# MoE phase: data-dependent number of slot turns, read from the routing table by every engine

A Trainium2 kernel in raw Bass, reviewed for correctness before it was run.

## The reference

~~~python
import numpy as np
import jax
import jax.numpy as jnp
def _softmax(x, axis=-1):
    return jax.nn.softmax(x, axis=axis)
def _gelu(x):
    return jax.nn.gelu(x, approximate=True)
def _silu(x):
    return jax.nn.silu(x)
def _sigmoid(x):
    return jax.nn.sigmoid(x)
def _layernorm(x, axis=-1, eps=1e-05):
    m = jnp.mean(x, axis=axis, keepdims=True)
    v = jnp.var(x, axis=axis, keepdims=True)
    return (x - m) / jnp.sqrt(v + eps)
def _scatter_add(tgt, idx, src, axis=0):
    return tgt.at[idx].add(src)
def _segment_sum(src, seg, n):
    return jax.ops.segment_sum(src, seg, n)
kernel_name = 'mk_adj_ffn_d1_adj_r2_43191f'
def setup_inputs(seed: int=0):
    np.random.seed(seed)
    _w = jnp.asarray
    def _rec_inputs():
        import jax
        import jax.numpy as jnp
        _gk = jax.random.key(seed)
        x = 7.22e-05 + 1 * jax.random.normal(jax.random.fold_in(_gk, 1), (2048, 256), jnp.float32)
        _a = jax.random.bernoulli(jax.random.fold_in(_gk, 2), 0.000976562, (2048, 2048))
        _a = jnp.logical_or(_a, jnp.eye(2048, dtype=bool))
        _af = _a.astype(jnp.float32)
        _af = _af * jax.random.uniform(jax.random.fold_in(_gk, 3), (2048, 2048), jnp.float32, 0.05, 1)
        adj = _af
        return (x, adj)
    x, adj = _rec_inputs()
    def _L0_gnn_setup():
        import jax, jax.numpy as jnp
        import numpy as np
        N = 8192
        F_IN = 256
        F_OUT = 256
        key = jax.random.key(seed)
        k = jax.random.split(key, 6)
        h = jax.random.normal(k[0], (N, F_IN), dtype=jnp.float32)
        adj = jax.random.uniform(k[1], (N, N), dtype=jnp.float32)
        W_neigh = jax.random.normal(k[2], (F_OUT, F_IN), dtype=jnp.float32) * (1.0 / np.sqrt(F_IN))
        b_neigh = jax.random.normal(k[3], (F_OUT,), dtype=jnp.float32) * 0.01
        W_self = jax.random.normal(k[4], (F_OUT, F_IN), dtype=jnp.float32) * (1.0 / np.sqrt(F_IN))
        b_self = jax.random.normal(k[5], (F_OUT,), dtype=jnp.float32) * 0.01
        return {'h': h, 'adj': adj, 'W_neigh': W_neigh, 'b_neigh': b_neigh, 'W_self': W_self, 'b_self': b_self}
    _L0_gnn_all = _L0_gnn_setup()
    _L0_gnn_in = {k: v for k, v in _L0_gnn_all.items() if k in ('W_neigh', 'b_neigh', 'W_self', 'b_self')}
    del _L0_gnn_all
    def _L0_ffn_setup():
        import jax, jax.numpy as jnp
        import numpy as np
        D_MODEL = 256
        N_EXPERTS = 8
        D_FF = 1024
        TOP_K = 2
        B, S = (2, 1024)
        key = jax.random.key(seed)
        ks = jax.random.split(key, 4)
        init = lambda k, shape, fan_in: jax.random.normal(k, shape, jnp.float32) / np.float32(np.sqrt(fan_in))
        return {'x': jax.random.normal(ks[0], (B, S, D_MODEL), jnp.float32), 'Wg': init(ks[1], (D_MODEL, N_EXPERTS), D_MODEL), 'bg': jnp.zeros((N_EXPERTS,), jnp.float32), 'W1': init(ks[2], (N_EXPERTS, D_MODEL, D_FF), D_MODEL), 'b1': jnp.zeros((N_EXPERTS, D_FF), jnp.float32), 'W2': init(ks[3], (N_EXPERTS, D_FF, D_MODEL), D_FF), 'b2': jnp.zeros((N_EXPERTS, D_MODEL), jnp.float32)}
    _L0_ffn_all = _L0_ffn_setup()
    _L0_ffn_in = {k: v for k, v in _L0_ffn_all.items() if k in ('Wg', 'bg', 'W1', 'b1', 'W2', 'b2')}
    del _L0_ffn_all
    return {'x': x, 'adj': adj, 'L0_gnn_W_neigh': _L0_gnn_in['W_neigh'], 'L0_gnn_b_neigh': _L0_gnn_in['b_neigh'], 'L0_gnn_W_self': _L0_gnn_in['W_self'], 'L0_gnn_b_self': _L0_gnn_in['b_self'], 'L0_ffn_Wg': _L0_ffn_in['Wg'], 'L0_ffn_bg': _L0_ffn_in['bg'], 'L0_ffn_W1': _L0_ffn_in['W1'], 'L0_ffn_b1': _L0_ffn_in['b1'], 'L0_ffn_W2': _L0_ffn_in['W2'], 'L0_ffn_b2': _L0_ffn_in['b2']}
def reference(x, adj, L0_gnn_W_neigh, L0_gnn_b_neigh, L0_gnn_W_self, L0_gnn_b_self, L0_ffn_Wg, L0_ffn_bg, L0_ffn_W1, L0_ffn_b1, L0_ffn_W2, L0_ffn_b2):
    import jax
    import jax.numpy as jnp
    def _L0_gnn_ref(h, adj, W_neigh, b_neigh, W_self, b_self):
        import jax, jax.numpy as jnp
        import numpy as np
        N = 8192
        F_IN = 256
        F_OUT = 256
        deg = jnp.sum(adj, axis=1, keepdims=True) + 1e-05
        adj_norm = adj / deg
        h_neigh = adj_norm @ h
        out = h_neigh @ W_neigh.T + b_neigh + h @ W_self.T + b_self
        return jax.nn.relu(out)
    def _L0_ffn_ref(x, Wg, bg, W1, b1, W2, b2):
        import jax, jax.numpy as jnp
        import numpy as np
        D_MODEL = 256
        N_EXPERTS = 8
        D_FF = 1024
        TOP_K = 2
        B, S = (2, 1024)
        b, s, d = x.shape
        xt = x.reshape(-1, d)
        logits = xt @ Wg + bg
        probs = jax.nn.softmax(logits, axis=-1)
        top_p, top_i = jax.lax.top_k(probs, TOP_K)
        top_p = top_p / top_p.sum(axis=-1, keepdims=True)
        T = xt.shape[0]
        combine = jnp.zeros((T, N_EXPERTS), x.dtype).at[jnp.arange(T)[:, None], top_i].add(top_p)
        h = jax.nn.relu(jnp.einsum('td,edf->etf', xt, W1) + b1[:, None, :])
        y = jnp.einsum('etf,efd->etd', h, W2) + b2[:, None, :]
        out = jnp.einsum('te,etd->td', combine, y)
        return out.reshape(b, s, d)
    x = x + _L0_gnn_ref(_layernorm(x, axis=-1), adj, L0_gnn_W_neigh, L0_gnn_b_neigh, L0_gnn_W_self, L0_gnn_b_self)
    x = x + _L0_ffn_ref(_layernorm(x, axis=-1)[None], L0_ffn_Wg, L0_ffn_bg, L0_ffn_W1, L0_ffn_b1, L0_ffn_W2, L0_ffn_b2)[0]
    return x
_drawn_inputs = setup_inputs
def setup_inputs(seed=0):
    import zlib
    import numpy as np
    out = dict(_drawn_inputs(seed))
    spreads = {'L0_ffn_bg': (0.0, 0.1), 'L0_ffn_b1': (0.0, 0.1), 'L0_ffn_b2': (0.0, 0.1)}
    factors = {'L0_gnn_b_neigh': 3.613, 'L0_gnn_b_self': 3.109}
    for name, (base, spread) in spreads.items():
        noise = np.random.default_rng([zlib.crc32(name.encode()), seed]).standard_normal(out[name].shape)
        drawn = base * np.exp(spread * noise) if base else spread * noise
        out[name] = jnp.asarray(drawn.astype(out[name].dtype))
    for name, factor in factors.items():
        out[name] = (out[name] * factor).astype(out[name].dtype)
    return out
~~~

## The kernel before

This version passed the check below.

Parts that the change does not touch are left out, as marked.

~~~python
from contextlib import ExitStack
import concourse.bass as bass
from concourse import mybir
F32 = mybir.dt.float32
F32R = mybir.dt.float32r
BF16 = mybir.dt.bfloat16
I32 = mybir.dt.int32
U32 = mybir.dt.uint32
ALU = mybir.AluOpType
ACT = mybir.ActivationFunctionType
AX = mybir.AxisListType
Rows = bass.IndirectOffsetOnAxis
P = 128
EPS = 1e-5
TOPK = 2
SLOT = 2 * P
NOWHERE = 1 << 20
def gnn_moe_kernel(nc, x, adj_t, wn_t, ws_t, b_neigh, b_self, wg, bg, w12, b1_t, b2, out):
    N, D = x.shape
    E, F = b1_t.shape[0], b1_t.shape[1] * b1_t.shape[2]
    T = N // P
    DC = D // P
    FC = F // P
    G1 = D + 2
    HALF = N // 2
    WW = DC * F + FC * D
    WCH = WW // 4
    SLOTS = (TOPK * N + E * SLOT - 1) // SLOT
    NS = SLOTS + 1
    PAIR_ROWS = E * N + SLOT
    assert T % 2 == 0 and SLOTS % 2 == 1 and DC == 2 and FC % 2 == 0 and WCH == F
    z_rows = nc.dram_tensor("z_rows", (N, D), F32, kind="Internal").ap()
    pairs = nc.dram_tensor("pairs", (PAIR_ROWS, 4), F32, kind="Internal").ap()
    with ExitStack() as ctx:
        def sb(name, shape, dt=F32):
            return ctx.enter_context(nc.sbuf_tensor(name, shape, dt))
        def sem(name):
            return ctx.enter_context(nc.semaphore(name))
        def sems(name, n=2):
            return [sem(f"{name}{j}") for j in range(n)]
        ident = sb("ident", [P, P])
        upper = sb("upper", [P, P], BF16)
        ones = sb("ones", [P, P], BF16)
        iota_e = sb("iota_e", [P, E])
        tokens = sb("tokens", [P, T], I32)
        wg_sb = sb("wg_sb", [P, DC, E])
        bg_sb = sb("bg_sb", [P, E])
        bias_n = sb("bias_n", [P, D])
# ... lines 49 to 74 left out
        warm = sb("warm", [P, 2])
        slot_i = sb("slot_i", [P, 2, TOPK], I32)
        pair = sb("pair", [P, 2, TOPK, 4])
        fill = sb("fill", [P, PAIR_ROWS // P, 4])
        thr = sb("thr", [1, 8])
        tri = sb("tri", [1, E, E])
        iota_s = sb("iota_s", [1, NS])
        tb8 = sb("tb8", [1, 2, E, E])
        cnt = sb("cnt", [1, 3, E])
        ge = sb("ge", [1, 2, NS, E])
        tab_f = sb("tab_f", [1, 4, NS])
        tab = sb("tab", [1, 2, NS], I32)
        w_raw = sb("w_raw", [P, 2, WW])
        b1_sb = sb("b1_sb", [P, 2, FC])
        b2_sb = sb("b2_sb", [P, 2, D])
        slot_pair = sb("slot_pair", [P, 2, 2, 4])
        kept = sb("kept", [P, 2, 2], I32)
        zg = sb("zg", [P, 2, 2, D])
        h_raw = sb("h_raw", [P, 2, 2 * SLOT])
        h_hi = sb("h_hi", [P, FC, SLOT], F32R)
        h_lo = sb("h_lo", [P, FC, SLOT], F32R)
        ex = sb("ex", [P, 2, 2])
        den = sb("den", [P, 2])
# ... lines 98 to 110 left out
        bank = [ctx.enter_context(nc.psum_tensor(f"bank{j}", [P, 512], F32)) for j in range(8)]
# ... lines 112 to 136 left out
        w_in, b_in, pair_in = sems("w_in"), sems("b_in"), sems("pair_in")
        w_hi_ready, w_lo_ready = sem("w_hi_ready"), sem("w_lo_ready")
        z_got = [sems(f"z_got{b}_") for b in range(2)]
        zt_ps, zt_hi_ready, zt_lo_ready = sem("zt_ps"), sem("zt_hi_ready"), sem("zt_lo_ready")
        hid_ps, hid_relu, hid_hi, hid_lo = sem("hid_ps"), sem("hid_relu"), sem("hid_hi"), sem("hid_lo")
        ex_ready, coef_step = sem("ex_ready"), sem("coef_step")
        y_ps, y_biased, y_ready = sem("y_ps"), sem("y_biased"), sem("y_ready")
        y_added = sems("y_added")
        idx_kept = sem("idx_kept")
        passed = {e: sem(f"passed_{e}") for e in ("sp", "pool", "dve")}
        NQ = FC // 2
        RELUS = [2 + 6 * (q // 2) + 4 * (q % 2) for q in range(NQ)]
        CHOICE = 4
        LN2 = 8
        def settle(eng, name):
            eng.sem_inc(passed[name], 1)
        with nc.Block() as block:
            @block.sync
            def _(sp):
                x_v = x.rearrange("(t p) d -> p t d", p=P)
                for j in range(4):
                    sp.dma_start(x_sb[:, 4 * j:4 * j + 4, :], x_v[:, 4 * j:4 * j + 4, :]).then_inc(x_in[j], 16)
                sp.dma_start(gw_raw[:, :, 0:D], wn_t.rearrange("(c p) f -> p c f", p=P)).then_inc(gw_in, 16)
                sp.dma_start(gw_raw[:, :, D:2 * D], ws_t.rearrange("(c p) f -> p c f", p=P)).then_inc(gw_in, 16)
                sp.dma_start(bias_n[:], b_neigh[None, :].to_broadcast([P, D])).then_inc(bias_in, 16)
                sp.dma_start(bias_s[:], b_self[None, :].to_broadcast([P, D])).then_inc(bias_in, 16)
                sp.dma_start(wg_sb[:], wg.rearrange("(c p) e -> p c e", p=P)).then_inc(bias_in, 16)
                sp.dma_start(bg_sb[:], bg[None, :].to_broadcast([P, E])).then_inc(bias_in, 16)
                for b in range(2):
                    sp.dma_start(adj_raw[:, b, :], adj_t[b]).then_inc(adj_in[b], 16)
# ... lines 167 to 169 left out
                sp.dma_start(b1_sb[:, 0, :], b1_t[0]).then_inc(b_in[0], 16)
                sp.dma_start(b2_sb[:, 0, :], b2[0:1, :].to_broadcast([P, D])).then_inc(b_in[0], 16)
                for b in range(2):
                    sp.wait_ge(adj_lo, 2 * b + 2)
# ... lines 174 to 183 left out
                for i in range(T - 4, T):
                    store(i, i % 2)
                def load_pairs(b, at):
                    rows = pairs[bass.ds(at, SLOT), :].rearrange("(j p) w -> p j w", p=P)
                    sp.dma_start(slot_pair[:, b, :, :], rows).then_inc(pair_in[b], 16)
                def first_row(s):
                    return sp.value_load(tab[0:1, 1, bass.ds(s, 1)], min_val=0, max_val=E * N)
                def expert(s):
                    return sp.value_load(tab[0:1, 0, bass.ds(s, 1)], min_val=0, max_val=E - 1)
                def load_weights(b, e):
                    sp.dma_start(w_raw[:, b, :], w12[bass.ds(e, 1)].rearrange("a p n -> (a p) n")).then_inc(w_in[b], 16)
                def hold(s, value):
                    sp.wait_ge(s, value)
                    settle(sp, "sp")
                def ahead(s, b, two=True):
                    if two:
                        hold(w_lo_ready, 4 * s + 4)
                        load_weights(b, expert(s + 2))
                        hold(zt_ps, s + 1)
                        hold(idx_kept, s + 1)
                        hold(ex_ready, s + 1)
                        load_pairs(b, first_row(s + 2))
                    if not isinstance(s, int) or s >= 1:
                        hold(y_biased, s)
                    e = expert(s + 1)
                    sp.dma_start(b1_sb[:, 1 - b, :], b1_t[bass.ds(e, 1)].rearrange("a p n -> (a p) n")).then_inc(b_in[1 - b], 16)
                    sp.dma_start(b2_sb[:, 1 - b, :], b2[bass.ds(e, 1), :].to_broadcast([P, D])).then_inc(b_in[1 - b], 16)
                for b in range(2):
                    for c in range(TOPK):
                        sp.wait_ge(pair_out[b][c], 16 * T // 2)
                load_pairs(0, 0)
                sp.wait_ge(table_ready, 1)
                load_pairs(1, first_row(1))
                load_weights(1, expert(1))
                for s in range(2):
                    ahead(s, s)
                with sp.Fori(1, (SLOTS - 3) // 2) as k:
                    for b in range(2):
                        ahead(2 * k + b, b)
                ahead(SLOTS - 3, 0)
                ahead(SLOTS - 2, 1, two=False)
                for j in range(2):
                    sp.wait_ge(y_added[j], 16 * SLOTS)
                    sp.wait_ge(x1_out[j], 16 * T // 2)
            @block.gpsimd
            def _(pool):
                pool.memset(ones[:], 1.0).then_inc(ones_ready, 1)
                pool.memset(ident[:], 0.0).then_inc(fill_ready, 1)
                pool.memset(upper[:], 1.0)
                pool.memset(fill[:], 0.0)
                pool.memset(pair[:], 0.0)
                pool.memset(zg[:], 0.0)
                pool.memset(tri[:], 1.0)
                pool.memset(g_hi[:, :, D:D + 1].bitcast(F32), 1.0)
                pool.memset(g_hi[:, :, D + 1:D + 2].bitcast(F32), 0.0)
                pool.iota(thr[:], [[SLOT, 8]], base=0, channel_multiplier=0, allow_small_or_imprecise_dtypes=True)
                pool.iota(iota_s[:], [[1, NS]], base=0, channel_multiplier=0, allow_small_or_imprecise_dtypes=True)
                pool.iota(iota_e[:], [[1, E]], base=0, channel_multiplier=0, allow_small_or_imprecise_dtypes=True)
                pool.iota(base0[:], [[N, E]], base=0, channel_multiplier=0, allow_small_or_imprecise_dtypes=True)
                pool.iota(first_rows[:], [[N // P, E]], base=0, channel_multiplier=0, allow_small_or_imprecise_dtypes=True)
                pool.memset(others[:], 1.0)
                pool.memset(eps[:], EPS)
                pool.iota(tokens[:], [[P, T]], base=0, channel_multiplier=1).then_inc(consts, 1)
                pool.wait_ge(consts, 1)
                pool.memset(fill[:, :, 0:1].bitcast(I32), NOWHERE).then_inc(fill_ready, 1)
                pool.affine_select(ident[:], ident[:], [[-1, P]], ALU.not_equal, 1.0, base=0, channel_multiplier=1)
                pool.affine_select(upper[:], upper[:], [[1, P]], ALU.is_gt, 0.0, base=0, channel_multiplier=-1)
                pool.affine_select(others[:], others[:], [[-1, P]], ALU.is_ge, 0.0, base=0, channel_multiplier=1)
                pool.affine_select(tri[:], tri[:], [[1, E], [-1, E]], ALU.is_ge, 0.0, base=0, channel_multiplier=0)
                pool.memset(thr[:, 0:1], -1.0).then_inc(consts, 1)
                pool.wait_ge(fill_out, 16)
                def scatter(i, b, k):
# ... lines 256 to 260 left out
                    pool.tensor_tensor(pair[:, b, :, 1], top[:, b, 1:2].to_broadcast([P, TOPK]), t0.to_broadcast([P, TOPK]), ALU.subtract)
                    pool.tensor_tensor(pair[:, b, :, 2], top[:, b, 0:TOPK], t0.to_broadcast([P, TOPK]), ALU.subtract).then_inc(pair_ready, 1)
                    pool.wait_ge(pair_ready, i + 1)
                    pool.wait_ge(slot_ready, i + 1)
                    settle(pool, "pool")
                    for c in range(TOPK):
                        pool.indirect_dma_start(pairs, Rows(slot_i[:, b, c:c + 1], 0), pair[:, b, c, :],
                                                None).then_inc(pair_out[b][c], 16)
                with pool.Fori(0, T // 2) as k:
                    for b in range(2):
                        scatter(2 * k + b, b, k)
                for b in range(2):
                    pool.wait_ge(z_out[b], 16 * T // 2)
                    pool.wait_ge(x1_out[b], 16 * T // 2)
                def gather(s, b, k):
                    pool.wait_ge(pair_in[b], 16 * k + 16)
                    if not isinstance(s, int) or s >= 2:
                        pool.wait_ge(zt_ps, s - 1)
                    settle(pool, "pool")
                    for j in range(2):
                        pool.indirect_dma_start(zg[:, b, j, :], None, z_rows, Rows(slot_pair[:, b, j, 0:1].bitcast(I32), 0),
                                                bounds_check=N - 1, oob_is_err=False).then_inc(z_got[b][j], 16)
                def add(s, b):
                    pool.wait_ge(y_ready, 2 * s + 2)
                    settle(pool, "pool")
                    for j in range(2):
                        pool.indirect_dma_start(out, Rows(kept[:, b, j:j + 1], 0), y_c[:, b, j, :], None,
                                                bounds_check=N - 1, oob_is_err=False,
                                                compute_op=ALU.add).then_inc(y_added[j], 16)
                    for j in range(2):
                        pool.wait_ge(y_added[j], 16 * s + 16)
                    settle(pool, "pool")
                def keep(b):
                    pool.tensor_copy(kept[:, b, :, None], slot_pair[:, b, :, 0:1].bitcast(I32)).then_inc(idx_kept, 1)
                for b in range(2):
                    gather(b, b, 0)
                    keep(b)
                def turn(s, b, k, more=True):
                    if more:
                        gather(s + 2, b, k + 1)
                    pool.wait_ge(idx_kept, s + 1)
                    add(s, b)
                    if more:
                        keep(b)
                with pool.Fori(0, (SLOTS - 3) // 2) as k:
                    for b in range(2):
                        turn(2 * k + b, b, k)
                turn(SLOTS - 3, 0, (SLOTS - 3) // 2)
                turn(SLOTS - 2, 1, 0, more=False)
                turn(SLOTS - 1, 0, 0, more=False)
            @block.scalar
            def _(act):
                act.wait_ge(ones_ready, 1)
                act.activation(warm[:, 0:1], ones[:, 0:1], ACT.Sqrt)
                act.wait_ge(gw_in, 32)
                act.activation(gw_hi[:], gw_raw[:], ACT.Copy).then_inc(gw_split, 1)
# ... lines 317 to 321 left out
                def features_high(i, b):
                    act.wait_ge(gs_ps, i + 1)
                    act.activation(g_hi[:, bass.ds(i, 1), 0:D], bank[2 + b][:, None, 0:D], ACT.Copy).then_inc(g_hi_ready, 1)
                rows_high(0, 0)
                with act.Fori(0, T // 2 - 1) as k:
                    for b in range(2):
                        rows_high(2 * k + b + 1, 1 - b)
# ... lines 329 to 364 left out
                act.activation(warm[:, 1:2], ones[:, 0:1], ACT.Exp)
                def high_w(b, c, k):
                    act.wait_ge(w_in[b], 16 * k + 16)
                    cols = slice(c * WCH, c * WCH + WCH)
                    act.activation(w_split(b, 0)[:, cols], w_raw[:, b, cols], ACT.Copy).then_inc(w_hi_ready, 1)
                def high_z(s):
                    act.wait_ge(zt_ps, s + 1)
                    act.activation(zt[:, 0:2 * D], bank[6][:], ACT.Copy).then_inc(zt_hi_ready, 1)
                def slot(s, b, k, more=True):
                    act.wait_ge(pair_in[b], 16 * k + 16)
                    if not isinstance(s, int) or s >= 1:
                        act.wait_ge(coef_step, 3 * s)
                    act.activation(ex[:], slot_pair[:, b, :, 1:3], ACT.Exp).then_inc(ex_ready, 1)
                    act.wait_ge(b_in[b], 32 * k + 32)
                    if more:
                        act.wait_ge(y_ps, s)
                    for q in range(NQ):
                        act.wait_ge(hid_ps, NQ * s + q + 1)
                        if not isinstance(s, int) or s > 0 or q >= 2:
                            act.wait_ge(hid_lo, NQ * s + q - 1)
                        for c in range(2):
                            act.activation(h_raw[:, q % 2, c * SLOT:c * SLOT + SLOT], bank[2 + q][:, c * SLOT:c * SLOT + SLOT],
                                           ACT.Relu, bias=b1_sb[:, b, 2 * q + c:2 * q + c + 1]).then_inc(hid_relu, 1)
                            if q % 2:
                                act.activation(h_hi[:, 2 * q + c, :], bank[2 + q][:, c * SLOT:c * SLOT + SLOT],
                                               ACT.Relu, bias=b1_sb[:, b, 2 * q + c:2 * q + c + 1]).then_inc(hid_relu, 1)
                        if q == 0 and (not isinstance(s, int) or s >= 1):
                            results(s - 1, 1 - b)
                    if more:
                        high_w(1 - b, 0, k + b)
                        high_w(1 - b, 1, k + b)
                        high_z(s + 1)
                        high_w(1 - b, 2, k + b)
                        high_w(1 - b, 3, k + b)
                def results(s, b):
                    act.wait_ge(y_biased, s + 1)
                    act.wait_ge(coef_step, 3 * s + 3)
                    if not isinstance(s, int) or s >= 2:
                        act.wait_ge(y_added[0], 16 * s - 16)
                        act.wait_ge(y_added[1], 16 * s - 16)
                    for j in range(2):
                        act.activation(y_c[:, b, j, :], y_b[:, j * D:j * D + D], ACT.Copy,
                                       scale=coef[:, b, j:j + 1]).then_inc(y_ready, 1)
                act.wait_ge(acc_done, T)
                for c in range(4):
                    high_w(0, c, 0)
                high_z(0)
                for s in range(2):
                    slot(s, s, 0)
                with act.Fori(1, SLOTS // 2) as k:
                    for b in range(2):
                        slot(2 * k + b, b, k)
                slot(SLOTS - 1, 0, SLOTS // 2, more=False)
                results(SLOTS - 1, 0)
            @block.vector
            def _(dve):
                own = [0]
                def link(ins):
                    own[0] += 1
                    ins.then_inc(dve_own, 1)
                    dve.wait_ge(dve_own, own[0])
                for j in range(4):
                    dve.wait_ge(x_in[j], 16)
                    for t in range(4 * j, 4 * j + 4):
                        last = dve.bn_stats(stats[:, t, :], x_sb[:, t, :])
                link(last)
                for t in range(T):
                    last = dve.bn_aggr(mv[:, t, :], stats[:, t, :])
                link(last)
                dve.tensor_scalar(ln[:, 0, :], mv[:, :, 1], EPS, None, ALU.add).then_inc(var_all, 1)
                dve.wait_ge(std_all, 1)
                link(dve.reciprocal(ln[:, 1, :], ln[:, 1, :]))
# ... lines 437 to 448 left out
                link(dve.tensor_tensor(bias[:], bias_n[:], bias_s[:], ALU.add))
                def rows_low(i, b, more=True):
                    dve.wait_ge(ht_hi, i + 1)
                    dve.tensor_tensor(zt[:, 2 * D * b + D:2 * D * b + 2 * D], bank[b][:, 0:D], zt[:, 2 * D * b:2 * D * b + D],
# ... lines 453 to 455 left out
                def features(i, b):
# ... lines 457 to 459 left out
                    dve.tensor_tensor(self_sb[:, bass.ds(i, 1), :], bank[2 + b][:, None, D:2 * D], bias[:, None, :],
                                      ALU.add).then_inc(g_done, 1)
                rows_low(0, 0)
                with dve.Fori(0, T // 2 - 2) as k:
# ... lines 464 to 481 left out
                def pick(i, b, step):
                    if step > 0:
                        dve.wait_ge(route, CHOICE * i + step)
                    if step == 0:
                        dve.wait_ge(logit_ps, i + 1)
                        dve.tensor_tensor(lg[:], bank[7][:, 0:E], bg_sb[:], ALU.add).then_inc(route, 1)
                    if step == 1:
                        if not isinstance(i, int) or i >= 2:
# ... lines 490 to 495 left out
                    if step == 3:
                        dve.tensor_tensor(hot[:], iota_e[:, None, :].to_broadcast([P, TOPK, E]),
                                          top_i[:, 0:TOPK, None].to_broadcast([P, TOPK, E]), ALU.is_equal).then_inc(route, 1)
                    if step == 4:
                        dve.tensor_tensor(mask[:, b, :], hot[:, 0, :], hot[:, 1, :], ALU.add).then_inc(mask_ready, 1)
                def place(i, b, k, step):
                    if step == 0:
# ... lines 503 to 505 left out
                    if step == 1:
# ... lines 507 to 510 left out
                        with nc.allow_low_precision(reason="row numbers, exact in float32 and as integers"):
                            dve.tensor_reduce(slot_i[:, b, :], hot_pos[:], AX.X, ALU.add).then_inc(slot_ready, 1)
                def turn(i, b, k, choose=True, placed=True, lows=True):
                    def after(n, plain=False):
                        dve.wait_ge(dve_own, LN2 * i + first + n)
                        if plain:
                            settle(dve, "dve")
                    dve.wait_ge(acc_done, i + 1)
                    dve.tensor_scalar(sm[:, 0:1], bank[b][:, D:D + 1], EPS, None, ALU.add).then_inc(dve_own, 1)
                    if placed:
                        place(i - 3, 1 - b, k + b - 2, 0)
# ... lines 522 to 526 left out
                    dve.scalar_tensor_tensor(out=xt[:, None, :], in0=bank[b][:, None, 0:D], scalar=sm[:, 1:2],
                                             in1=self_sb[:, bass.ds(i, 1), :], op0=ALU.mult, op1=ALU.add).then_inc(acc_read, 1)
                    if placed:
                        place(i - 3, 1 - b, k + b - 2, 1)
# ... lines 531 to 535 left out
                    dve.scalar_tensor_tensor(out=x1[:, b, None, :], in0=xt[:, None, :], scalar=0.0, in1=x_sb[:, bass.ds(i, 1), :],
                                             op0=ALU.max, op1=ALU.add).then_inc(dve_own, 1)
                    if choose:
                        pick(i - 2, b, 2)
# ... lines 540 to 557 left out
                    dve.scalar_tensor_tensor(out=sm[:, 7:8], in0=mv[:, 0, 1:2], scalar=EPS, in1=sm[:, 6:7],
                                             op0=ALU.add, op1=ALU.mult).then_inc(dve_own, 1)
                    after(7)
                    dve.scalar_tensor_tensor(out=sm[:, 8:9], in0=sm[:, 7:8], scalar=1.5, in1=sm[:, 5:6],
                                             op0=ALU.add, op1=ALU.mult).then_inc(dve_own, 1)
                    after(8)
                    dve.tensor_scalar(z[:, b, :], x1[:, b, :], mv[:, 0, 0:1], sm[:, 8:9], ALU.subtract,
# ... lines 565 to 584 left out
                dve.wait_ge(rank_ps, T + 1)
                tlink(dve.tensor_tensor(cnt[:, 0, :], bank[5][r0, 0:E], base0[r0, :], ALU.subtract))
                tlink(dve.tensor_tensor(tb8[:, 0], cnt[:, 0, :, None].to_broadcast([1, E, E]), thr[:, None, :].to_broadcast([1, E, 8]), ALU.is_gt))
                tlink(dve.tensor_reduce(cnt[:, 1, :], tb8[:, 0], AX.X, ALU.add))
                tlink(dve.tensor_tensor(tb8[:, 1], tri[:], cnt[:, 1, None, :].to_broadcast([1, E, E]), ALU.mult))
                tlink(dve.tensor_reduce(cnt[:, 2, :], tb8[:, 1], AX.X, ALU.add))
                tlink(dve.tensor_tensor(ge[:, 0], iota_s[:, :, None].to_broadcast([1, NS, E]), cnt[:, 2, None, :].to_broadcast([1, NS, E]), ALU.is_ge))
                dve.tensor_reduce(tab_f[:, 0, :], ge[:, 0], AX.X, ALU.add)
                tlink(dve.tensor_tensor(ge[:, 1], ge[:, 0], cnt[:, 1, None, :].to_broadcast([1, NS, E]), ALU.mult))
                tlink(dve.tensor_reduce(tab_f[:, 1, :], ge[:, 1], AX.X, ALU.add))
                tlink(dve.tensor_tensor(tab_f[:, 2, :], iota_s[:], tab_f[:, 1, :], ALU.subtract))
                tlink(dve.tensor_scalar(tab_f[:, 2, :], tab_f[:, 2, :], float(SLOT), None, ALU.mult))
                tlink(dve.scalar_tensor_tensor(out=tab_f[:, 3, :], in0=tab_f[:, 0, :], scalar=float(N), in1=tab_f[:, 2, :],
                                               op0=ALU.mult, op1=ALU.add))
                dve.tensor_scalar(tab[:, 0, :], tab_f[:, 0, :], float(E - 1), None, ALU.min)
                dve.tensor_scalar(tab[:, 1, :], tab_f[:, 3, :], float(E * N), None, ALU.min).then_inc(table_ready, 1)
                def low_w(b, c, s):
                    dve.wait_ge(w_hi_ready, 4 * s + c + 1)
                    cols = slice(c * WCH, c * WCH + WCH)
                    dve.tensor_tensor(w_split(b, 1)[:, cols], w_raw[:, b, cols], w_split(b, 0)[:, cols],
                                      ALU.subtract).then_inc(w_lo_ready, 1)
                def low_z(s):
                    dve.wait_ge(zt_hi_ready, s + 1)
                    dve.tensor_tensor(zt[:, 2 * D:4 * D], bank[6][:], zt[:, 0:2 * D], ALU.subtract).then_inc(zt_lo_ready, 1)
                def slot(s, b, k, more=True):
                    dve.wait_ge(ex_ready, s + 1)
                    if not isinstance(s, int) or s >= 2:
                        dve.wait_ge(y_ready, 2 * s - 2)
                    dve.tensor_scalar(den[:], ex[:, :, 0], 1.0, None, ALU.add).then_inc(coef_step, 1)
                    dve.wait_ge(coef_step, 3 * s + 1)
                    dve.reciprocal(den[:], den[:]).then_inc(coef_step, 1)
# ... lines 616 to 620 left out
                        hi = h_hi[:, 2 * q:2 * q + 2, :].rearrange("p a t -> p (a t)")
                        if q % 2 == 0:
                            dve.tensor_copy(hi, raw).then_inc(hid_hi, 1)
                            dve.wait_ge(hid_hi, NQ // 2 * s + q // 2 + 1)
                        dve.tensor_tensor(h_lo[:, 2 * q:2 * q + 2, :].rearrange("p a t -> p (a t)"), raw, hi,
                                          ALU.subtract).then_inc(hid_lo, 1)
                    if more:
                        low_w(1 - b, 0, s + 1)
                        low_w(1 - b, 1, s + 1)
                        low_z(s + 1)
                        low_w(1 - b, 2, s + 1)
                        low_w(1 - b, 3, s + 1)
                    dve.wait_ge(y_ps, s + 1)
                    if not isinstance(s, int) or s >= 1:
                        dve.wait_ge(y_ready, 2 * s)
                    dve.tensor_tensor(y_b[:].rearrange("p (j d) -> p j d", j=2), bank[b][:].rearrange("p (j d) -> p j d", j=2),
                                      b2_sb[:, b, None, :].to_broadcast([P, 2, D]), ALU.add).then_inc(y_biased, 1)
                for c in range(4):
                    low_w(0, c, 0)
                low_z(0)
                for s in range(2):
                    slot(s, s, 0)
                with dve.Fori(1, SLOTS // 2) as k:
                    for b in range(2):
                        slot(2 * k + b, b, k)
                slot(SLOTS - 1, 0, SLOTS // 2, more=False)
            @block.tensor
            def _(pe):
                pe.wait_ge(consts, 2)
                def rows_t(i, b):
                    pe.wait_ge(hn_ready, i + 1)
                    if not isinstance(i, int) or i >= 2:
                        pe.wait_ge(ht_lo, i - 1)
                    for c in range(DC):
                        last = pe.transpose(bank[b][:, c * P:c * P + P], hn[:, b, c * P:c * P + P], ident[:])
                    last.then_inc(ht_ps, 1)
                def products(out_ap, terms):
                    for n, (o, w, m) in enumerate(terms):
                        last = pe.matmul(o, w, m, start=(n == 0), stop=(n == len(terms) - 1), skip_group_check=True)
                    return last
                def features(i, b):
                    pe.wait_ge(ht_lo, i + 1)
# ... lines 663 to 666 left out
                    for c in range(DC):
                        cc = slice(c * P, c * P + P)
                        terms += [(bank[2 + b][:], hi[:, cc], gw_hi[:, c, :]), (bank[2 + b][:], hi[:, cc], gw_lo[:, c, :]),
                                  (bank[2 + b][:], lo[:, cc], gw_hi[:, c, :])]
                    products(None, terms).then_inc(gs_ps, 1)
                pe.wait_ge(gw_split, 2)
                rows_t(0, 0)
# ... lines 674 to 692 left out
                def transpose_z(i, b):
# ... lines 694 to 696 left out
                    for c in range(DC):
                        last = pe.transpose(bank[6][:, c * P:c * P + P], z[:, b, c * P:c * P + P], ident[:])
                    last.then_inc(zt_r_ps, 1)
                def logits(i):
                    pe.wait_ge(zt_r_sb, i + 1)
                    if not isinstance(i, int) or i >= 1:
                        pe.wait_ge(route, CHOICE * i - CHOICE + 1)
                    for c in range(DC):
                        last = pe.matmul(bank[7][:, 0:E], ztf[:, c * P:c * P + P], wg_sb[:, c, :], start=(c == 0), stop=(c == DC - 1))
                    last.then_inc(logit_ps, 1)
                def ranks(i, b):
                    if isinstance(i, int) and i == 0:
# ... lines 709 to 713 left out
                    pe.matmul(bank[5][:, 0:E], upper[:], mask[:, b, :], start=False, stop=True,
                              skip_group_check=True).then_inc(rank_ps, 1)
                def tile(i, b, back=3):
                    pe.wait_ge(adj_lo, 2 * i + 1)
# ... lines 718 to 743 left out
                pe.wait_ge(hot_used, T)
                pe.matmul(bank[5][:, 0:E], others[:], mask[:, 1, :], start=False, stop=True,
                          skip_group_check=True).then_inc(rank_ps, 1)
                def transpose_slot(s, b, k):
                    for j in range(2):
                        pe.wait_ge(z_got[b][j], 16 * k + 16)
                    if not isinstance(s, int) or s >= 1:
                        pe.wait_ge(zt_lo_ready, s)
                    for j in range(2):
                        for c in range(DC):
                            last = pe.transpose(bank[6][:, c * SLOT + j * P:c * SLOT + j * P + P], zg[:, b, j, c * P:c * P + P], ident[:])
                    last.then_inc(zt_ps, 1)
                def slot(s, b, k, more=True):
                    w_hi, w_lo = w_split(b, 0), w_split(b, 1)
                    z_hi, z_lo = zt[:, 0:2 * D], zt[:, 2 * D:4 * D]
                    pe.wait_ge(zt_lo_ready, s + 1)
                    pe.wait_ge(w_lo_ready, 4 * s + 2)
                    for q in range(NQ):
                        if not isinstance(s, int) or s >= 1:
                            pe.wait_ge(hid_relu, RELUS[-1] * (s - 1) + RELUS[q])
                        for c in range(2):
                            o = bank[2 + q][:, c * SLOT:c * SLOT + SLOT]
                            terms = []
                            for d in range(DC):
                                f = slice(d * F + (2 * q + c) * P, d * F + (2 * q + c) * P + P)
                                t = slice(d * SLOT, d * SLOT + SLOT)
                                terms += [(o, w_hi[:, f], z_hi[:, t]), (o, w_hi[:, f], z_lo[:, t]), (o, w_lo[:, f], z_hi[:, t])]
                            last = products(o, terms)
                        last.then_inc(hid_ps, 1)
                    if more:
                        transpose_slot(s + 1, 1 - b, k + b)
                    pe.wait_ge(w_lo_ready, 4 * s + 4)
                    if not isinstance(s, int) or s >= 2:
                        pe.wait_ge(y_biased, s - 1)
                    for j in range(2):
                        o = bank[b][:, j * D:j * D + D]
                        t = slice(j * P, j * P + P)
                        for c in range(FC):
                            if j == 0 and c % 2 == 0:
                                pe.wait_ge(hid_lo, NQ * s + c // 2 + 1)
                            d = slice(DC * F + c * D, DC * F + c * D + D)
                            pe.matmul(o, h_hi[:, c, t], w_hi[:, d], start=(c == 0), stop=False, skip_group_check=True)
                            pe.matmul(o, h_hi[:, c, t], w_lo[:, d], start=False, stop=False, skip_group_check=True)
                            last = pe.matmul(o, h_lo[:, c, t], w_hi[:, d], start=False, stop=(c == FC - 1), skip_group_check=True)
                    last.then_inc(y_ps, 1)
                transpose_slot(0, 0, 0)
                for s in range(2):
                    slot(s, s, 0)
                with pe.Fori(1, SLOTS // 2) as k:
                    for b in range(2):
                        slot(2 * k + b, b, k)
                slot(SLOTS - 1, 0, SLOTS // 2, more=False)
def kernel(x, adj, L0_gnn_W_neigh, L0_gnn_b_neigh, L0_gnn_W_self, L0_gnn_b_self, L0_ffn_Wg, L0_ffn_bg,
           L0_ffn_W1, L0_ffn_b1, L0_ffn_W2, L0_ffn_b2):
    import numpy as np
    import concourse.bacc as bacc
    from concourse.bass_utils import run_bass_kernel_spmd
    x, adj, w1, b1, w2, b2 = (np.asarray(a) for a in (x, adj, L0_ffn_W1, L0_ffn_b1, L0_ffn_W2, L0_ffn_b2))
# ... lines 802 to 819 left out
    for name, a in arrays.items():
        arrays[name] = a = np.ascontiguousarray(a)
        args[name] = nc.dram_tensor(name, a.shape, mybir.dt.from_np(a.dtype), kind="ExternalInput").ap()
    out = nc.dram_tensor("out", x.shape, F32, kind="ExternalOutput").ap()
# ... lines 824 to 826 left out
~~~

## The change

The expert phase ran a fixed 23 slots, although routing usually fills fewer. The change counts the slots that routing really uses, stores the index of the last turn (a pair of slots) beside the slot table, and lets each of the five engines load it and skip later turns with an `If` inside its loop. The special last-slot paths go away: every slot prefetches its successors, and the table grows so that prefetches past the end land on filler rows. The sync engine also holds the early weight loads until the first two token gathers have landed.

~~~diff
--- before.py
+++ after.py
@@ -25,11 +25,12 @@
     HALF = N // 2
     WW = DC * F + FC * D
     WCH = WW // 4
     SLOTS = (TOPK * N + E * SLOT - 1) // SLOT
-    NS = SLOTS + 1
+    TURNS = (SLOTS + 1) // 2
+    NS = 2 * TURNS + 2
     PAIR_ROWS = E * N + SLOT
-    assert T % 2 == 0 and SLOTS % 2 == 1 and DC == 2 and FC % 2 == 0 and WCH == F
+    assert T % 2 == 0 and DC == 2 and FC % 2 == 0 and WCH == F
     z_rows = nc.dram_tensor("z_rows", (N, D), F32, kind="Internal").ap()
     pairs = nc.dram_tensor("pairs", (PAIR_ROWS, 4), F32, kind="Internal").ap()
     with ExitStack() as ctx:
         def sb(name, shape, dt=F32):
@@ -83,8 +84,12 @@
         cnt = sb("cnt", [1, 3, E])
         ge = sb("ge", [1, 2, NS, E])
         tab_f = sb("tab_f", [1, 4, NS])
         tab = sb("tab", [1, 2, NS], I32)
+        turn_slot = sb("turn_slot", [1, TURNS])
+        used = sb("used", [1, TURNS])
+        last_f = sb("last_f", [1, 1])
+        last_turn = sb("last_turn", [1, 1], I32)
         w_raw = sb("w_raw", [P, 2, WW])
         b1_sb = sb("b1_sb", [P, 2, FC])
         b2_sb = sb("b2_sb", [P, 2, D])
         slot_pair = sb("slot_pair", [P, 2, 2, 4])
@@ -149,8 +154,11 @@
         CHOICE = 4
         LN2 = 8
         def settle(eng, name):
             eng.sem_inc(passed[name], 1)
+        def last_of(eng):
+            eng.wait_ge(table_ready, 1)
+            return eng.value_load(last_turn[0:1, 0:1], min_val=0, max_val=TURNS - 1)
         with nc.Block() as block:
             @block.sync
             def _(sp):
                 x_v = x.rearrange("(t p) d -> p t d", p=P)
@@ -194,16 +202,17 @@
                     sp.dma_start(w_raw[:, b, :], w12[bass.ds(e, 1)].rearrange("a p n -> (a p) n")).then_inc(w_in[b], 16)
                 def hold(s, value):
                     sp.wait_ge(s, value)
                     settle(sp, "sp")
-                def ahead(s, b, two=True):
-                    if two:
-                        hold(w_lo_ready, 4 * s + 4)
-                        load_weights(b, expert(s + 2))
-                        hold(zt_ps, s + 1)
-                        hold(idx_kept, s + 1)
-                        hold(ex_ready, s + 1)
-                        load_pairs(b, first_row(s + 2))
+                def ahead(s, b):
+                    hold(w_lo_ready, 4 * s + 4)
+                    if isinstance(s, int) and s == 0:
+                        gathered(1)
+                    load_weights(b, expert(s + 2))
+                    hold(zt_ps, s + 1)
+                    hold(idx_kept, s + 1)
+                    hold(ex_ready, s + 1)
+                    load_pairs(b, first_row(s + 2))
                     if not isinstance(s, int) or s >= 1:
                         hold(y_biased, s)
                     e = expert(s + 1)
                     sp.dma_start(b1_sb[:, 1 - b, :], b1_t[bass.ds(e, 1)].rearrange("a p n -> (a p) n")).then_inc(b_in[1 - b], 16)
@@ -213,18 +222,23 @@
                         sp.wait_ge(pair_out[b][c], 16 * T // 2)
                 load_pairs(0, 0)
                 sp.wait_ge(table_ready, 1)
                 load_pairs(1, first_row(1))
+                last = last_of(sp)
+                def gathered(b):
+                    for j in range(2):
+                        sp.wait_ge(z_got[b][j], 16)
+                    settle(sp, "sp")
+                gathered(0)
                 load_weights(1, expert(1))
                 for s in range(2):
                     ahead(s, s)
-                with sp.Fori(1, (SLOTS - 3) // 2) as k:
-                    for b in range(2):
-                        ahead(2 * k + b, b)
-                ahead(SLOTS - 3, 0)
-                ahead(SLOTS - 2, 1, two=False)
+                with sp.Fori(1, TURNS) as k:
+                    with sp.If(k < last + 1):
+                        for b in range(2):
+                            ahead(2 * k + b, b)
                 for j in range(2):
-                    sp.wait_ge(y_added[j], 16 * SLOTS)
+                    sp.wait_ge(y_added[j], 32 * last + 32)
                     sp.wait_ge(x1_out[j], 16 * T // 2)
             @block.gpsimd
             def _(pool):
                 pool.memset(ones[:], 1.0).then_inc(ones_ready, 1)
@@ -237,8 +251,9 @@
                 pool.memset(g_hi[:, :, D:D + 1].bitcast(F32), 1.0)
                 pool.memset(g_hi[:, :, D + 1:D + 2].bitcast(F32), 0.0)
                 pool.iota(thr[:], [[SLOT, 8]], base=0, channel_multiplier=0, allow_small_or_imprecise_dtypes=True)
                 pool.iota(iota_s[:], [[1, NS]], base=0, channel_multiplier=0, allow_small_or_imprecise_dtypes=True)
+                pool.iota(turn_slot[:], [[2, TURNS]], base=0, channel_multiplier=0, allow_small_or_imprecise_dtypes=True)
                 pool.iota(iota_e[:], [[1, E]], base=0, channel_multiplier=0, allow_small_or_imprecise_dtypes=True)
                 pool.iota(base0[:], [[N, E]], base=0, channel_multiplier=0, allow_small_or_imprecise_dtypes=True)
                 pool.iota(first_rows[:], [[N // P, E]], base=0, channel_multiplier=0, allow_small_or_imprecise_dtypes=True)
                 pool.memset(others[:], 1.0)
@@ -294,21 +309,16 @@
                     pool.tensor_copy(kept[:, b, :, None], slot_pair[:, b, :, 0:1].bitcast(I32)).then_inc(idx_kept, 1)
                 for b in range(2):
                     gather(b, b, 0)
                     keep(b)
-                def turn(s, b, k, more=True):
-                    if more:
-                        gather(s + 2, b, k + 1)
-                    pool.wait_ge(idx_kept, s + 1)
-                    add(s, b)
-                    if more:
-                        keep(b)
-                with pool.Fori(0, (SLOTS - 3) // 2) as k:
-                    for b in range(2):
-                        turn(2 * k + b, b, k)
-                turn(SLOTS - 3, 0, (SLOTS - 3) // 2)
-                turn(SLOTS - 2, 1, 0, more=False)
-                turn(SLOTS - 1, 0, 0, more=False)
+                last = last_of(pool)
+                with pool.Fori(0, TURNS) as k:
+                    with pool.If(k < last + 1):
+                        for b in range(2):
+                            gather(2 * k + b + 2, b, k + 1)
+                            pool.wait_ge(idx_kept, 2 * k + b + 1)
+                            add(2 * k + b, b)
+                            keep(b)
             @block.scalar
             def _(act):
                 act.wait_ge(ones_ready, 1)
                 act.activation(warm[:, 0:1], ones[:, 0:1], ACT.Sqrt)
@@ -369,15 +379,15 @@
                     act.activation(w_split(b, 0)[:, cols], w_raw[:, b, cols], ACT.Copy).then_inc(w_hi_ready, 1)
                 def high_z(s):
                     act.wait_ge(zt_ps, s + 1)
                     act.activation(zt[:, 0:2 * D], bank[6][:], ACT.Copy).then_inc(zt_hi_ready, 1)
-                def slot(s, b, k, more=True):
+                def slot(s, b, k):
                     act.wait_ge(pair_in[b], 16 * k + 16)
                     if not isinstance(s, int) or s >= 1:
                         act.wait_ge(coef_step, 3 * s)
                     act.activation(ex[:], slot_pair[:, b, :, 1:3], ACT.Exp).then_inc(ex_ready, 1)
                     act.wait_ge(b_in[b], 32 * k + 32)
-                    if more:
+                    if not isinstance(s, int) or s >= 1:
                         act.wait_ge(y_ps, s)
                     for q in range(NQ):
                         act.wait_ge(hid_ps, NQ * s + q + 1)
                         if not isinstance(s, int) or s > 0 or q >= 2:
@@ -389,14 +399,13 @@
                                 act.activation(h_hi[:, 2 * q + c, :], bank[2 + q][:, c * SLOT:c * SLOT + SLOT],
                                                ACT.Relu, bias=b1_sb[:, b, 2 * q + c:2 * q + c + 1]).then_inc(hid_relu, 1)
                         if q == 0 and (not isinstance(s, int) or s >= 1):
                             results(s - 1, 1 - b)
-                    if more:
-                        high_w(1 - b, 0, k + b)
-                        high_w(1 - b, 1, k + b)
-                        high_z(s + 1)
-                        high_w(1 - b, 2, k + b)
-                        high_w(1 - b, 3, k + b)
+                    high_w(1 - b, 0, k + b)
+                    high_w(1 - b, 1, k + b)
+                    high_z(s + 1)
+                    high_w(1 - b, 2, k + b)
+                    high_w(1 - b, 3, k + b)
                 def results(s, b):
                     act.wait_ge(y_biased, s + 1)
                     act.wait_ge(coef_step, 3 * s + 3)
                     if not isinstance(s, int) or s >= 2:
@@ -410,13 +419,14 @@
                     high_w(0, c, 0)
                 high_z(0)
                 for s in range(2):
                     slot(s, s, 0)
-                with act.Fori(1, SLOTS // 2) as k:
-                    for b in range(2):
-                        slot(2 * k + b, b, k)
-                slot(SLOTS - 1, 0, SLOTS // 2, more=False)
-                results(SLOTS - 1, 0)
+                last = last_of(act)
+                with act.Fori(1, TURNS) as k:
+                    with act.If(k < last + 1):
+                        for b in range(2):
+                            slot(2 * k + b, b, k)
+                results(2 * last + 1, 1)
             @block.vector
             def _(dve):
                 own = [0]
                 def link(ins):
@@ -587,16 +597,19 @@
                 tlink(dve.tensor_tensor(tb8[:, 0], cnt[:, 0, :, None].to_broadcast([1, E, E]), thr[:, None, :].to_broadcast([1, E, 8]), ALU.is_gt))
                 tlink(dve.tensor_reduce(cnt[:, 1, :], tb8[:, 0], AX.X, ALU.add))
                 tlink(dve.tensor_tensor(tb8[:, 1], tri[:], cnt[:, 1, None, :].to_broadcast([1, E, E]), ALU.mult))
                 tlink(dve.tensor_reduce(cnt[:, 2, :], tb8[:, 1], AX.X, ALU.add))
+                dve.tensor_tensor(used[:], turn_slot[:], cnt[:, 2, E - 1:E].to_broadcast([1, TURNS]), ALU.is_lt)
                 tlink(dve.tensor_tensor(ge[:, 0], iota_s[:, :, None].to_broadcast([1, NS, E]), cnt[:, 2, None, :].to_broadcast([1, NS, E]), ALU.is_ge))
+                dve.tensor_reduce(last_f[:], used[:], AX.X, ALU.add)
                 dve.tensor_reduce(tab_f[:, 0, :], ge[:, 0], AX.X, ALU.add)
                 tlink(dve.tensor_tensor(ge[:, 1], ge[:, 0], cnt[:, 1, None, :].to_broadcast([1, NS, E]), ALU.mult))
                 tlink(dve.tensor_reduce(tab_f[:, 1, :], ge[:, 1], AX.X, ALU.add))
                 tlink(dve.tensor_tensor(tab_f[:, 2, :], iota_s[:], tab_f[:, 1, :], ALU.subtract))
                 tlink(dve.tensor_scalar(tab_f[:, 2, :], tab_f[:, 2, :], float(SLOT), None, ALU.mult))
                 tlink(dve.scalar_tensor_tensor(out=tab_f[:, 3, :], in0=tab_f[:, 0, :], scalar=float(N), in1=tab_f[:, 2, :],
                                                op0=ALU.mult, op1=ALU.add))
+                dve.tensor_scalar(last_turn[:], last_f[:], -1.0, None, ALU.add)
                 dve.tensor_scalar(tab[:, 0, :], tab_f[:, 0, :], float(E - 1), None, ALU.min)
                 dve.tensor_scalar(tab[:, 1, :], tab_f[:, 3, :], float(E * N), None, ALU.min).then_inc(table_ready, 1)
                 def low_w(b, c, s):
                     dve.wait_ge(w_hi_ready, 4 * s + c + 1)
@@ -605,9 +618,9 @@
                                       ALU.subtract).then_inc(w_lo_ready, 1)
                 def low_z(s):
                     dve.wait_ge(zt_hi_ready, s + 1)
                     dve.tensor_tensor(zt[:, 2 * D:4 * D], bank[6][:], zt[:, 0:2 * D], ALU.subtract).then_inc(zt_lo_ready, 1)
-                def slot(s, b, k, more=True):
+                def slot(s, b):
                     dve.wait_ge(ex_ready, s + 1)
                     if not isinstance(s, int) or s >= 2:
                         dve.wait_ge(y_ready, 2 * s - 2)
                     dve.tensor_scalar(den[:], ex[:, :, 0], 1.0, None, ALU.add).then_inc(coef_step, 1)
@@ -623,14 +636,13 @@
                             dve.tensor_copy(hi, raw).then_inc(hid_hi, 1)
                             dve.wait_ge(hid_hi, NQ // 2 * s + q // 2 + 1)
                         dve.tensor_tensor(h_lo[:, 2 * q:2 * q + 2, :].rearrange("p a t -> p (a t)"), raw, hi,
                                           ALU.subtract).then_inc(hid_lo, 1)
-                    if more:
-                        low_w(1 - b, 0, s + 1)
-                        low_w(1 - b, 1, s + 1)
-                        low_z(s + 1)
-                        low_w(1 - b, 2, s + 1)
-                        low_w(1 - b, 3, s + 1)
+                    low_w(1 - b, 0, s + 1)
+                    low_w(1 - b, 1, s + 1)
+                    low_z(s + 1)
+                    low_w(1 - b, 2, s + 1)
+                    low_w(1 - b, 3, s + 1)
                     dve.wait_ge(y_ps, s + 1)
                     if not isinstance(s, int) or s >= 1:
                         dve.wait_ge(y_ready, 2 * s)
                     dve.tensor_tensor(y_b[:].rearrange("p (j d) -> p j d", j=2), bank[b][:].rearrange("p (j d) -> p j d", j=2),
@@ -638,13 +650,14 @@
                 for c in range(4):
                     low_w(0, c, 0)
                 low_z(0)
                 for s in range(2):
-                    slot(s, s, 0)
-                with dve.Fori(1, SLOTS // 2) as k:
-                    for b in range(2):
-                        slot(2 * k + b, b, k)
-                slot(SLOTS - 1, 0, SLOTS // 2, more=False)
+                    slot(s, s)
+                last = last_of(dve)
+                with dve.Fori(1, TURNS) as k:
+                    with dve.If(k < last + 1):
+                        for b in range(2):
+                            slot(2 * k + b, b)
             @block.tensor
             def _(pe):
                 pe.wait_ge(consts, 2)
                 def rows_t(i, b):
@@ -752,9 +765,9 @@
                     for j in range(2):
                         for c in range(DC):
                             last = pe.transpose(bank[6][:, c * SLOT + j * P:c * SLOT + j * P + P], zg[:, b, j, c * P:c * P + P], ident[:])
                     last.then_inc(zt_ps, 1)
-                def slot(s, b, k, more=True):
+                def slot(s, b, k):
                     w_hi, w_lo = w_split(b, 0), w_split(b, 1)
                     z_hi, z_lo = zt[:, 0:2 * D], zt[:, 2 * D:4 * D]
                     pe.wait_ge(zt_lo_ready, s + 1)
                     pe.wait_ge(w_lo_ready, 4 * s + 2)
@@ -769,10 +782,9 @@
                                 t = slice(d * SLOT, d * SLOT + SLOT)
                                 terms += [(o, w_hi[:, f], z_hi[:, t]), (o, w_hi[:, f], z_lo[:, t]), (o, w_lo[:, f], z_hi[:, t])]
                             last = products(o, terms)
                         last.then_inc(hid_ps, 1)
-                    if more:
-                        transpose_slot(s + 1, 1 - b, k + b)
+                    transpose_slot(s + 1, 1 - b, k + b)
                     pe.wait_ge(w_lo_ready, 4 * s + 4)
                     if not isinstance(s, int) or s >= 2:
                         pe.wait_ge(y_biased, s - 1)
                     for j in range(2):
@@ -788,12 +800,13 @@
                     last.then_inc(y_ps, 1)
                 transpose_slot(0, 0, 0)
                 for s in range(2):
                     slot(s, s, 0)
-                with pe.Fori(1, SLOTS // 2) as k:
-                    for b in range(2):
-                        slot(2 * k + b, b, k)
-                slot(SLOTS - 1, 0, SLOTS // 2, more=False)
+                last = last_of(pe)
+                with pe.Fori(1, TURNS) as k:
+                    with pe.If(k < last + 1):
+                        for b in range(2):
+                            slot(2 * k + b, b, k)
 def kernel(x, adj, L0_gnn_W_neigh, L0_gnn_b_neigh, L0_gnn_W_self, L0_gnn_b_self, L0_ffn_Wg, L0_ffn_bg,
            L0_ffn_W1, L0_ffn_b1, L0_ffn_W2, L0_ffn_b2):
     import numpy as np
     import concourse.bacc as bacc
~~~

## The check

The check is the build for the chip, then a run in the instruction-level simulator with its race detector on. The run must end, and the outputs must be finite and agree with the reference within bounds. The ways it can end:

A. it passes
B. a data race: two accesses to the same memory (SBUF, PSUM or DRAM) that nothing orders, a PSUM bank conflict among them
C. a semaphore race: a wait that different increments can meet, or an increment or clear that is not ordered with a wait and can change what the wait sees
D. deadlock or hang: instructions wait on each other for ever, whether the build finds the cycle, the simulator stops, or the run times out
E. NaN or inf turns up in an output or on the way
F. wrong values: finite, but they differ from the reference by more than the check allows
G. a read of memory that was never written or still holds another tile's data, or an access out of bounds
H. the build refuses the kernel: no space, an operand or instruction that the hardware rules do not allow, or a check of the builder such as low-precision accumulation
I. the chip stops the program with an error

## The review, before the run

**Sizes.** N=2048 and E=8 give `SLOTS` = 6143 // 256 = 23, `TURNS` = 12 and `NS` = 26. The largest table index is `s + 2` with s = 2·11 + 1, that is 25, so it is in range.

**Turn count.** `cnt[:, 2, E-1]` is the inclusive slot total, between 16 and 23. `used` marks 2t < total, so `last_f` = ceil(total/2), from 8 to 12. `last_turn` is therefore 7 to 11, inside `max_val=TURNS - 1`. Turns 0..last cover slots 0..2·last+1, which is every used slot. The float-to-int32 conversion is exact.

**Ordering of the new table values.**
- `used` is followed by the `tlink` on `ge[:, 0]` before `last_f` reads it.
- More `tlink`s stand between `last_f` and `last_turn`.
- `last_turn` is written before the instruction that increments `table_ready`. `tab[:, 0, :]` already relied on the same order.
- `last_of` waits for `table_ready` on each engine, and `last_turn` is never rewritten.
- `turn_slot` is filled before the `consts` increment, like `iota_s`.

**Prefetch past the end.** For s ≥ total, the expert is clamped to 7 and the row to E·N = 16384. The load then reads rows 16384..16639, exactly the filler tail of `pairs`. NOWHERE indices leave `zg` at old finite data and drop the adds. The old kernel met this whenever fewer than 23 slots were used.

**Counts in the last turn, L = last.**
- `pair_in[0]`: one initial load plus `ahead(0)`..`ahead(2L)` gives 16L+32. `gather(2L+2)` waits for 16(L+1)+16, the same.
- `w_in[0]` also reaches 16L+32, which `high_w(0, c, L+1)` needs.
- `z_got[0]`: `transpose_slot(2L+2, 0, L+1)` waits for 16L+32, from the gather at pool turn L.
- `b_in[0]`: slot 2L needs 32L+32 and receives it from `ahead(2L-1)`.
- `idx_kept`: `ahead(2L+1)` needs 2L+2, reached when slot 2L+1 is kept in the preceding turn.
- `y_ready`: the loop supplies results 0..2L and `results(2 * last + 1, 1)` supplies the last, giving 4L+4. The final `add` waits for that.
- `y_added`: 2L+2 adds give 32L+32, which is the final wait on sync. The scalar tail waits for 32L, so `y_c[1]` is free.

**Deadlock.** PE slot 2L+1 transposes slot 2L+2 before its y matmuls. That gather precedes `add(2L)` on the pool and needs `ahead(2L)`. `gathered(0)` and `gathered(1)` wait on gathers whose pair loads sync has already issued, and those gathers need no later weight load. No cycle appears.

**Semaphore meeting.** Gathers 2 and 3, which also increment `z_got`, need pair loads that sync issues after its new waits. They cannot satisfy those waits early.

**Reuse.**
- `w_raw[b]` is reloaded after `w_lo_ready` 4s+4.
- `slot_pair[b]` is reloaded after the transpose, keep and exp holds.
- `b1_sb` and `b2_sb` are reloaded after `y_biased`.
- `zg` is rewritten after `zt_ps`.
- `w_split(1 - b)` is rewritten only after `y_ps` reaches s; omitting the wait at s = 0 removes a wait for zero.
- PSUM banks keep their old guards: `bank[6]` by `zt_lo_ready`, hidden banks by `hid_relu`, y banks by `y_biased`.

**Build.** The new buffers and wider tables add a few hundred bytes per partition and no semaphores. `slot` on the vector engine loses `k`; its visible body does not use it. The local `last` names in PE helpers do not clash.

**Least trusted place.** The tail deserves the least trust. The weight load for slot 2L+3, the bias loads for slot 2L+2 and the gather for slot 2L+3 are never awaited by an explicit wait on their own semaphores. Nothing reads or overwrites their targets, so no memory race follows. Only an end-of-kernel clear or in-flight check could object. Second is whether engine-level `If`, and `value_load` on all five engines, build and stay within the registers.

Chances: A 72%, B 4%, C 8%, D 4%, E 1%, F 2%, G 2%, H 6%, I 1%.

Forecast: A.

## The result

The version failed with a semaphore race.

~~~text
SemaphoreRace: The program ends on core 0 but no engine of the core is ordered after these semaphore increments. Wait for each on core 0 before the program ends (a plain Pool drain also waits for Pool's own DMAs):
  semaphore $152 b_in0: SP (I-455) (incremented it to 336), SP (I-460) (incremented it to 352)
~~~

## The repair

A later version passed the same check. Against the failing version:

~~~diff
--- before.py
+++ after.py
@@ -231,19 +231,23 @@
                 gathered(0)
                 load_weights(1, expert(1))
                 for s in range(2):
                     ahead(s, s)
                 with sp.Fori(1, TURNS) as k:
                     with sp.If(k < last + 1):
                         for b in range(2):
                             ahead(2 * k + b, b)
                 for j in range(2):
-                    sp.wait_ge(y_added[j], 32 * last + 32)
+                    hold(y_added[j], 32 * last + 32)
+                hold(b_in[0], 32 * last + 64)
+                hold(w_in[1], 16 * last + 32)
+                for j in range(2):
+                    hold(z_got[1][j], 16 * last + 32)
                     sp.wait_ge(x1_out[j], 16 * T // 2)
             @block.gpsimd
             def _(pool):
                 pool.memset(ones[:], 1.0).then_inc(ones_ready, 1)
                 pool.memset(ident[:], 0.0).then_inc(fill_ready, 1)
                 pool.memset(upper[:], 1.0)
                 pool.memset(fill[:], 0.0)
                 pool.memset(pair[:], 0.0)
                 pool.memset(zg[:], 0.0)
~~~

## Why

**Fault.** The change removes the special tail, so each turn that runs prefetches for a slot that may never run. At the end of the last turn some of those loads raise a semaphore to a count that nobody waits for. The failing ones come from this line in `ahead`, and from the `b2_sb` line after it:

`sp.dma_start(b1_sb[:, 1 - b, :], b1_t[bass.ds(e, 1)].rearrange("a p n -> (a p) n")).then_inc(b_in[1 - b], 16)`

**Arithmetic.** Call the value of `last` L.
- `b_in[0]` starts with 32 from the two loads for slot 0.
- Every odd call `ahead(1)`, `ahead(3)`, ..., `ahead(2L+1)` has `b` = 1 and adds 32. That is L+1 calls, so the final value is 32L + 64.
- The tool's top value is 352, so L = 9.
- The last turn is k = 9, and `ahead(19)` takes `b_in[0]` from 320 to 336 and then to 352.
- The only waiter in the printed code is `act.wait_ge(b_in[b], 32 * k + 32)`. Its last visit with `b` = 0 is slot 18 with k = 9, which asks for 320. Slot 20, which would ask for 352, is skipped by `with act.If(k < last + 1):`.

SP itself then waits only for `y_added` and `x1_out`. The two bias loads increment neither of these, so the program can end with both increments outstanding.

The version before had no such loads. Its `ahead(SLOTS - 2, 1, two=False)` loaded only the biases of slot 22, and slot 22 waited for them.

**Two more loose ends, by the same count.**
- `w_in[1]` ends at 16L + 32 = 176. The last `high_w(1 - b, 0, k + b)` on that buffer waits for 160.
- `z_got[1][j]` ends at 176. The last `transpose_slot` on that buffer also waits for 160.
- Both belong to slot 2L+3 = 21. The tail waits of `pair_in`, `w_in[0]`, `z_got[0]` and `b_in[1]` all reach their final counts.

**Repair.** `hold(b_in[0], 32 * last + 64)` waits for exactly 352, so SP is ordered after both increments the message names. This is a real cure: the wait completes only when both loads have finished. `hold(w_in[1], 16 * last + 32)` and `hold(z_got[1][j], 16 * last + 32)` do the same for the other two loose ends. The `x1_out` wait is unchanged except that it sits in a second loop. Turning `sp.wait_ge(y_added[j], ...)` into `hold` keeps the same threshold and adds a `settle` increment; it does not cover the named increments.

**Not settled.** The message names only `b_in0`. Whether the checker stops at the first semaphore, or already counted the weight load and the gather as ordered in some other way, is not shown. For the gather, the tool says that a plain Pool drain would cover Pool's own DMAs, but whether one takes place is not shown. No run shown has the `b_in[0]` wait alone, so it is not known whether the other new waits, or the added `settle`, were needed to pass.

## On a chip

The outputs would probably be unharmed, since by the code nothing reads the biases loaded for slot 20. A load or its increment could still land after the program has ended, and the Trainium skill's page "DMA: Bandwidth & Descriptors" requires a DMA semaphore to be 0 at its first DMA use, so a following program could be disturbed. That last step is inference; no chip run or account of the runtime's clean-up is shown.

## The review in hindsight

The review found the cause, named it as the place of least trust, and still forecast A. It wrote that "the bias loads for slot 2L+2" and two other transfers "are never awaited", which matches the tool's report on `b_in0`.

The step that went wrong is the weight given to what it wrote next: "Nothing reads or overwrites their targets, so no memory race follows. Only an end-of-kernel clear or in-flight check could object." Both sentences hold: no memory race was reported, and the objection came from a check at the end of the program. The review gave such a check little weight, with 8% on C. The check's semaphore letter covers DMA increments that no engine is ordered after when the program ends, whatever becomes of the data.

The code offered a warning. The version before trimmed its tail so that every load was awaited (`two=False`, `more=False`), and SP ended by waiting for the last adds and stores. The count for `b_in[0]` was done only for slot 2L (32L + 32). Carried one step further to the final value of 32L + 64, it gives a surplus of 32, which should have moved the weight from A to C.

## What to carry to other kernels

When a fixed loop with a trimmed tail becomes a data-dependent one that always prefetches ahead, compare each DMA semaphore's final value with the largest value any engine waits for. A surplus can fail this check even when no instruction reads the loaded data. Either leave out of the last trip the loads for slots that will not run, together with every wait that counts on them, or wait at the end for the exact final count, written in terms of the runtime trip number.
